# A change to a kernel

A Trainium2 kernel in raw Bass. Each change is traced through the code before it is run; then its result is given, and at the end why.

## The inputs

From the reference program:

~~~python
kernel_name = 'mk_flamingo_gated_d2_seqx_r4_b9a48d'
~~~

The reference program's inputs, by name, type and shape:

~~~text
x: float32 [16, 112, 256]
ctx_1024: float32 [16, 375, 256]
g_xattn: float32 [2]
g_ffn: float32 [2]
L0_xattn_Wq: float32 [16, 256, 16]
L0_xattn_bq: float32 [16, 16]
L0_xattn_Wk: float32 [16, 256, 16]
L0_xattn_bk: float32 [16, 16]
L0_xattn_Wv: float32 [16, 256, 16]
L0_xattn_bv: float32 [16, 16]
L0_xattn_Wo: float32 [256, 256]
L0_xattn_bo: float32 [256]
L0_ffn_router_w: float32 [256, 14]
L0_ffn_rms_w: float32 [14, 256]
L0_ffn_w1: float32 [14, 256, 512]
L0_ffn_w2: float32 [14, 512, 256]
L0_ffn_rms_w_s: float32 [2, 256]
L0_ffn_w1_s: float32 [2, 256, 512]
L0_ffn_w2_s: float32 [2, 512, 256]
L1_xattn_Wq: float32 [256, 256]
L1_xattn_bq: float32 [256]
L1_xattn_Wk: float32 [256, 256]
L1_xattn_bk: float32 [256]
L1_xattn_Wv: float32 [256, 256]
L1_xattn_bv: float32 [256]
L1_xattn_Wo: float32 [256, 256]
L1_xattn_bo: float32 [256]
L1_ffn_router_w: float32 [4, 256]
L1_ffn_rn_g: float32 [256]
L1_ffn_rn_b: float32 [256]
L1_ffn_w1: float32 [4, 256, 512]
L1_ffn_ln_g: float32 [4, 512]
L1_ffn_ln_b: float32 [4, 512]
L1_ffn_w2: float32 [4, 512, 256]
L1_ffn_on_g: float32 [256]
L1_ffn_on_b: float32 [256]
~~~

## The kernel

This version passes the check below. Parts that the changes do not touch are left out, as marked.

~~~python
from contextlib import ExitStack
import concourse.bass as bass
from concourse import mybir
ALU = mybir.AluOpType
ACT = mybir.ActivationFunctionType
AX = mybir.AxisListType.X
F32 = mybir.dt.float32
BF16 = mybir.dt.bfloat16
U32 = mybir.dt.uint32
P = 128
B, T, D = 16, 112, 256
S, SC, C = 375, 3, 125
# ... lines 13 to 15 left out
GB = 4
# ... lines 17 to 20 left out
E0, E0S, E1 = 14, 2, 4
QW = 2 * T
LN_EPS = 1e-5
# ... lines 24 to 29 stand in the diff
    engine.wait_ge(sem, value)
def three_products(nc, out, left, right, first=True, last=True):
# ... lines 32 to 37 left out
class Core:
    def __init__(self, nc, ctx):
# ... lines 40 to 50 stand in the diff
        self.tg_f = self.sb("tg_f", [P, 2], F32)
        self.mv = self.sb("mv", [T, B, 2], F32)
        self.rstd = self.sb("rstd", [T, B], F32)
        self.gate = self.sb("gate", [T, 2, B], F32)
        self.pos = self.sb("pos", [T, 2, B], mybir.dt.int32)
        self.rstd2 = self.sb("rstd2", [T, B], F32)
        self.ps = ctx.enter_context(nc.psum_tensor("ps", [P, 8, 512], F32))
    def sb(self, name, shape, dt, ctx=None):
        return (ctx or self.ctx).enter_context(self.nc.sbuf_tensor(name, shape, dt))
    def sem(self, name):
# ... lines 61 to 69 stand in the diff
        self.b, self.half, self.odd = b, half, odd
def turn(b):
    return Turn(b, b // 2, b % 2)
class Ring(Turn):
    def __init__(self, quarter, slot):
        super().__init__(4 * quarter + slot, 2 * quarter + slot // 2, slot % 2)
# ... lines 76 to 82 stand in the diff
        JJ = P // (2 * DH)
# ... lines 84 to 105 left out
        oT = sb("oT", [P, T], F32)
# ... lines 107 to 113 stand in the diff
        psMX = k.ps[:, 4:6, :]
# ... lines 115 to 121 left out
        FILL = -(-NBLK // B)
# ... lines 123 to 128 left out
        first_q = [sem(f"qfirst{q}") for q in ("sp", "pool")]
# ... lines 130 to 135 left out
        rows = lambda g: slice(GB * g, GB * (g + 1))
# ... lines 137 to 140 left out
        one_set, ones_in, v_ones, passed, zero_set = sem("oneset"), sem("onesin"), sem("vones"), sem("passed"), sem("zeroset")
        ctx_in = [sem(f"ctxin{i}") for i in range(2)]
        a_full, a_hi, a_lo, y_full, y_used, y_st, y_var, act_q = (
            sem(s) for s in ("afull", "ahi", "alo", "yfull", "yused", "yst", "yvar", "actq"))
        k_sp, k_pool = ([sem(f"kin{q}{i}") for i in range(4)] for q in ("sp", "pool"))
# ... lines 146 to 166 left out
        def run(eng, emit):
# ... lines 168 to 170 left out
            with eng.Fori(0, 2) as i:
                for u in range(3, 7):
                    at = lambda r: Ring(i + (u + r) // 4, (u + r) % 4)
                    emit(at(-1), at(0), at(1), (at(3),), (at(4),), (at(5),))
            for b in range(11, B + 1):
                at = lambda r: ring(b + r) if b + r < B else None
# ... lines 177 to 194 left out
        def stack_queries(eng, batches, pieces, stacked):
# ... lines 196 to 202 stand in the diff
                    if not isinstance(l.b, int) or l.b >= 2:
                        sp.wait_ge(ctx_lo, l.b - 1)
                    sp.sem_inc(passed, 1)
                    sp.dma_start(ctxF[:, l.odd], a["ctxT"][bass.ds(l.b, 1)].rearrange("b (t p) s -> p (b t) s", p=P))\
# ... lines 207 to 239 left out
                def tokens(g):
                    sp.dma_start(k.xs[:, rows(g), :], a["x"][rows(g)].rearrange("b t d -> t b d")).then_inc(x_in[g], 16)
# ... lines 242 to 429 left out
            def _(act):
# ... lines 431 to 505 left out
                nc.scalar.activation(raw[:, 3], raw[:, 3], ACT.Copy, scale=k.tg_x[:, 0:1]).then_inc(wo_scaled, 1)
# ... lines 507 to 509 left out
                nc.scalar.activation(bo_b[:], bo_b[:], ACT.Copy, scale=k.tg_x[:T, 0:1]).then_inc(bo_scaled, 1)
# ... lines 511 to 515 left out
                def fill(b):
                    blocks = slice(FILL * b.b, min(FILL * (b.b + 1), NBLK)) if isinstance(b.b, int) else bass.ds(b.b * FILL, FILL)
                    count = blocks.stop - blocks.start if isinstance(b.b, int) else FILL
# ... lines 519 to 525 stand in the diff
                        act.wait_ge(zero_set, 1)
                    for s in range(NJ):
                        row, g = values_at(p, b, s)
                        if row is not None and s % 2 == 1:
                            act.wait_ge(pv_full, row.b * NH + g + 1)
                            at_least(act, o_full, row.b * NH + g)
                            nc.scalar.activation(oT[:], psPV, ACT.Copy).then_inc(o_copied, 1)
                        of, j = scores_at(p, b, s)
                        if of is not None:
                            act.wait_ge(st_full, of.b * NJ + j + 1)
                            at_least(act, pv_full, of.b * NH + j // 2 - 1)
                            nc.scalar.activation(Pf[:, j % PB], psST[:C, j % 2, :, 0:SC * T], ACT.Exp, scale=DH ** -0.5).then_inc(exp_done, 1)
# ... lines 538 to 547 left out
                        if b is not None and s == 6:
                            fill(b)
# ... lines 550 to 557 stand in the diff
                    pool.wait_ge(ctx_hi, row.b + 1)
                    nc.gpsimd.tensor_tensor(ctxL[:, row.odd], ctxF[:, row.odd], ctxH[:, row.odd], ALU.subtract).then_inc(ctx_lo, 1)
# ... lines 560 to 566 left out
                def emit(p, b, n, ws, x, l):
# ... lines 568 to 578 left out
                    elif b is not None and 8 <= b.b < 8 + NG:
# ... lines 580 to 582 left out
                        for r in range(GB * (b.b - 8), GB * (b.b - 7)):
                            nc.gpsimd.tensor_tensor(k.xs[:, r, :], k.xs[:, r, :], bo_b[:], ALU.add).then_inc(offset_done, 1)
# ... lines 585 to 588 left out
                pool.wait_ge(id_zero, 1)
# ... lines 590 to 596 stand in the diff
                low(1)
# ... lines 598 to 608 left out
                pool.wait_ge(k.filled, 16 * -(-NBLK // FILL))
                pool.wait_ge(offset_done, B)
            @block.vector
            def _(dve):
# ... lines 613 to 619 left out
                def normed(g):
                    dve.wait_ge(root_done, g + 1)
                    nc.vector.reciprocal(k.rstd[:, rows(g)], root[:, rows(g)]).then_inc(rstd_done, 1)
# ... lines 623 to 672 left out
                def finish(b, g):
# ... lines 674 to 676 left out
                    nc.vector.tensor_tensor(
                        attn[:, bass.ds(b.b, 1), g * QH * DH:(g + 1) * QH * DH].rearrange("p o (h d) -> p (o h) d", d=DH),
                        psO[:, :, 0:DH], rden[:, g % 2, :].unsqueeze(2).broadcast_to([T, QH, DH]), ALU.mult).then_inc(o_free, 1)
                def rows_low(g, t):
                    dve.wait_ge(a_hi, KD * g + t + 1)
                    nc.vector.scalar_tensor_tensor(aT[1][:, g % 2, t, :], psA(g, t), bias[:, 2, t:t + 1], aT[0][:, g % 2, t, :],
                                                   ALU.add, ALU.subtract).then_inc(a_lo, 1)
                def add_rows(n):
                    dve.wait_ge(y_full, n + 1)
                    nc.vector.tensor_tensor(k.xs[:, n, :], psY(n), k.xs[:, n, :], ALU.add).then_inc(y_used, 1)
                def row_moments(n):
                    dve.wait_ge(y_used, n + 1)
                    nc.vector.bn_stats(stats[:, n, :], k.xs[:, n, :]).then_inc(y_st, 1)
                def emit(p, b, n, ws, x, l):
# ... lines 691 to 693 left out
                    for s in range(NJ):
# ... lines 695 to 710 left out
                        if b is None and p is not None and s == 3:
# ... lines 712 to 717 stand in the diff
                for t in range(KD):
# ... lines 719 to 725 left out
                for r in range(B):
                    dve.wait_ge(y_st, r + 1)
                    nc.vector.bn_aggr(k.mv[:, r, :], stats[:, r, :]).then_inc(y_var, 1)
                dve.wait_ge(y_var, B)
def linker(engine, sem):
    count = [0]
    def link(ins):
        count[0] += 1
        ins.then_inc(sem, 1)
        engine.wait_ge(sem, count[0])
# ... lines 736 to 745 left out
def route(nc, k, name, router_dram, E, gate, eps, factor, ctx, rms=None, affine=None):
    EP = max(E, 8)
    sb = lambda n_, shape, dt: k.sb(f"{name}_r_{n_}", shape, dt, ctx)
    sem = lambda n_: k.sem(f"{name}_r_{n_}")
# ... lines 750 to 752 left out
    iota_i, iota = sb("iotai", [T, EP], mybir.dt.int32), sb("iota", [T, EP], F32)
# ... lines 754 to 756 left out
    ones = sb("ones", [P, T], F32)
    sums = sb("sums", [T, 2 * E], F32)
    r_in, iota_done, parts_done, sums_full, full, exp_ready, exp_done, step = (
# ... lines 760 to 766 stand in the diff
        @block.gpsimd
        def _(pool):
            nc.gpsimd.iota(iota_i[:], pattern=[[1, EP]], base=0, channel_multiplier=0).then_inc(iota_done, 1)
        @block.tensor
        def _(pe):
            pe.wait_ge(parts_done, 1)
            if affine:
                for t in range(KD):
                    last = nc.tensor.matmul(k.ps[:T, 1, 0:2 * E], ones[:], rt[:, t, :], start=t == 0, stop=t == KD - 1)
# ... lines 776 to 786 left out
        def _(dve):
            link = linker(dve, step)
            tt, ts = nc.vector.tensor_tensor, nc.vector.tensor_scalar
            dve.wait_ge(r_in, 16)
            dve.wait_ge(iota_done, 1)
            link(nc.vector.tensor_copy(iota[:], iota_i[:]))
            if affine:
                scale, offset, rstd = affine
# ... lines 795 to 864 left out
        self.scale = E0 + e if shared else e
# ... lines 866 to 872 left out
        self.block = u - 2 * SH if self.shared is None else None
# ... lines 874 to 877 left out
def l0_experts(nc, k, a, xd, yd, filled, ahead):
    with ExitStack() as ctx:
        sb = lambda name, shape, dt: k.sb("f0_" + name, shape, dt, ctx)
        sem = lambda name: k.sem("f0_" + name)
        E = E0
# ... lines 883 to 888 left out
        xg = sb("xg", [P, 3, D], F32)
# ... lines 890 to 892 left out
        yo = sb("yo", [P, 3, D], F32)
# ... lines 894 to 899 left out
        iota = sb("iota", [T, 2 * E + NBLK], F32)
# ... lines 901 to 905 left out
        top, gate = sb("top", [T, 2, B], F32), k.gate
        red, red2 = sb("red", [T, B], F32), sb("red2", [T, B], F32)
        cnt, nblk, incl, base = (sb(n_, [T, E], F32) for n_ in ("cnt", "nblk", "incl", "base"))
        cmp = yo[:T].rearrange("p i d -> p (i d)")
        ones_e = sb("ones", [T, E], F32)
        posf, pos = sb("posf", [T, 2, B], F32), k.pos
# ... lines 912 to 917 left out
        xg_in = [sem(f"xgin{i}") for i in range(3)]
        y_st = [sem(f"yst{i}") for i in range(3)]
        (rw_in, r_in, made, tri_done, w1_hi, w1_lo, w2_hi, w2_lo, eps_set, root_done, step, xn_dve,
         xn_act, x_full, x_hi, x_lo, rp_done, logits_done, exp_ready, exp_done, mb_done, rank_done, pos_done, bexp_done,
         scattered, t_full, t_hi, t_lo, up_full, act_done, h_hi, h_lo, y_full, y_out, ys_used, rms_done, ms_done, norm_done) = (
            sem(s) for s in ("rwin", "rin", "made", "tri", "w1hi", "w1lo", "w2hi", "w2lo", "epsset", "root",
# ... lines 924 to 953 left out
        def shared_before(u):
# ... lines 955 to 961 stand in the diff
                sp.dma_start(rw[:, E0:, :], a["F0_rms_w_s"]).then_inc(rw_in, 16)
# ... lines 963 to 976 left out
                for b in range(NBLK + XG_AHEAD):
                    if b < NBLK:
                        if b >= 3:
                            sp.wait_ge(t_full, b - 2)
                        sp.dma_start(xg[:, b % 3, :], xd[b * P:(b + 1) * P, :]).then_inc(xg_in[b % 3], 16)
                    d = b - XG_AHEAD
                    if d >= 0:
                        sp.wait_ge(y_out, d + 1)
                        sp.dma_start(yd[d * P:(d + 1) * P, :], yo[:, d % 3, :]).then_inc(y_st[d % 3], 16)
                for i in range(3):
                    sp.wait_ge(y_st[i], 16 * len(range(i, NBLK, 3)))
            @block.gpsimd
            def _(pool):
                nc.gpsimd.iota(iota_i[:, 0:E], pattern=[[-1, E]], base=E, channel_multiplier=0).then_inc(made, 1)
                nc.gpsimd.iota(iota_i[:, E:2 * E], pattern=[[P, E]], base=0, channel_multiplier=0).then_inc(made, 1)
                nc.gpsimd.iota(iota_i[:, 2 * E:], pattern=[[1, NBLK]], base=0, channel_multiplier=0).then_inc(made, 1)
                nc.gpsimd.memset(tri[:], 1.0).then_inc(tri_done, 1)
                pool.wait_ge(tri_done, 1)
                nc.gpsimd.affine_select(out=tri[:], in_=tri[:], compare_op=ALU.is_gt, fill=0.0, base=0,
                                        pattern=[[1, T]], channel_multiplier=-1).then_inc(tri_done, 1)
# ... lines 997 to 1035 left out
            def _(pe):
# ... lines 1037 to 1085 left out
                def up(s):
                    pe.wait_ge(w1_lo, s.shared + 1)
                    weights = lambda i, t, m: w1[i][:, SLOTS_S[s.shared], t, m * P:(m + 1) * P]
                    at = 2 * s.part * T
# ... lines 1090 to 1143 left out
            def _(act):
# ... lines 1145 to 1149 left out
                for b in range(0, B, GB):
                    nc.scalar.activation(k.xn[:, b, :], k.xs[:, b, :], ACT.Identity, bias=nmean[:, b:b + 1],
                                         scale=sc[:, b:b + 1]).then_inc(xn_act, 1)
# ... lines 1153 to 1214 left out
            def _(dve):
                link = linker(dve, step)
                tt, ts, stt = nc.vector.tensor_tensor, nc.vector.tensor_scalar, nc.vector.scalar_tensor_tensor
# ... lines 1218 to 1293 left out
                def place():
# ... lines 1295 to 1302 left out
                    at = cmp[:, E * E:E * E + 2 * B * E].rearrange("p (i b e) -> p i b e", i=2, b=B)
# ... lines 1304 to 1328 left out
                def add_shared(s):
                    dve.wait_ge(y_full, s.u + 1)
                    for q in range(2):
                        b = 2 * s.part + q
                        at_least(dve, ys_used, B * s.shared)
                        stt(k.xs[:, b, :], k.ps[:T, 4 + s.odd, q * D:(q + 1) * D], k.tg_f[:T, 0:1], k.xs[:, b, :],
                            ALU.mult, ALU.add).then_inc(ys_used, 1)
# ... lines 1336 to 1338 left out
                for s in range(-2, UNITS):
# ... lines 1340 to 1356 left out
                    if 0 <= s < len(LOADS) - FIRST_LOADS:
                        l = LOADS[FIRST_LOADS + s]
                        split1(l)
                        if LOW_POOL <= l.n < len(LOADS) - 1:
# ... lines 1361 to 1369 stand in the diff
        self.w1 = [sb(f"w1{p}", [P, E1, KD, HID], BF16) for p in ("hi", "lo")]
        self.w2 = [sb(f"w2{p}", [P, E1, HM, D], BF16) for p in ("hi", "lo")]
        self.ln = sb("ln", [P, 2, E1, HM], F32)
        self.on = sb("on", [T, 2, D], F32)
        self.offset = sb("offset", [T, E1], F32)
        self.logits = sb("logits", [T, B, E1], F32)
        self.gate = sb("gate", [T, 2, B], F32)
        self.pos = sb("pos", [T, 2, B], mybir.dt.int32)
        self.bexp = sb("bexp", [1, 2, NB1], mybir.dt.int32)
        self.trib = sb("trib", [T, 2, T], BF16)
        self.order, self.ones = sb("order", [T, E1], F32), sb("ones", [T, E1], F32)
        self.iota = sb("iota", [T, MOST + NB1], F32)
# ... lines 1382 to 1384 left out
        self.at = sb("at", [T, 2, HB, E1], F32)
# ... lines 1386 to 1389 left out
        self.nblk, self.incl, self.base = (sb(n, [T, E1], F32) for n in ("nblk", "incl", "base"))
# ... lines 1391 to 1416 left out
def gates(nc, f, link):
    ts = nc.vector.tensor_scalar
# ... lines 1419 to 1422 left out
    link(nc.vector.scalar_tensor_tensor(f.total[:], f.total[:], L1_GATE_EPS, f.sum[:], ALU.mult, ALU.add))
    link(ts(f.total[:], f.total[:], 1.0, None, ALU.add))
    link(nc.vector.reciprocal(f.gate[:, 0, :], f.total[:]))
    return nc.vector.tensor_tensor(f.gate[:, 1, :], f.gate[:, 0, :], f.sum[:], ALU.mult)
def bases(nc, f, link, h):
    tt, ts = nc.vector.tensor_tensor, nc.vector.tensor_scalar
    link(tt(f.grid[:], f.rank[:, HB, :].unsqueeze(2).broadcast_to([T, E1, MOST]),
            f.iota[:, 0:MOST].unsqueeze(1).broadcast_to([T, E1, MOST]), ALU.is_gt))
# ... lines 1431 to 1437 stand in the diff
    for i in range(2):
        link(tt(f.at[:, i], f.pick[:, h, i], f.tmp[:], ALU.mult))
    link(nc.vector.reduce_sum(f.posf[:], f.at[:], AX))
    return nc.vector.tensor_copy(f.pos[:, :, f.half(h)], f.posf[:])
def block_experts(nc, f, link, h):
    link(nc.vector.tensor_tensor(f.of[:], f.iota[0:1, MOST:].unsqueeze(2).broadcast_to([1, NB1, E1]),
                                 f.incl[0:1].unsqueeze(1).broadcast_to([1, NB1, E1]), ALU.is_ge))
    link(nc.vector.reduce_sum(f.bexf[:], f.of[:], AX))
    return nc.vector.tensor_scalar(f.bexp[:, h, :], f.bexf[:], float(E1 - 1), None, ALU.min)
# ... lines 1447 to 1449 left out
        last = nc.tensor.matmul(rank[:, d:, :], f.trib[:, 1, :], f.Mb[:, 0:HB + 1 - d, :], start=False, stop=d == HB)
    return last
def l1_attention(nc, k, a, yd, xd, f1, ahead):
    with ExitStack() as ctx:
        sb = lambda name, shape, dt: k.sb("a1_" + name, shape, dt, ctx)
        sem = lambda name: k.sem("a1_" + name)
# ... lines 1456 to 1468 left out
        yg = sb("yg", [T, 2, B, D], F32)
# ... lines 1470 to 1489 left out
        ones = sb("ones", [P, T], F32)
# ... lines 1491 to 1493 left out
        r_in, vec_in, rt_done, rp_done, off_full, off_done, w_hi, w_lo, log_full, log_done, on_done = (
# ... lines 1495 to 1500 stand in the diff
        SPLIT_FROM, LOW_FROM = 3, 4
# ... lines 1502 to 1505 left out
        yg_in = [sem(f"ygin{b}") for b in range(B)]
# ... lines 1507 to 1523 left out
        cols = lambda p: slice(2 * p * T, 2 * (p + 1) * T)
# ... lines 1525 to 1531 stand in the diff
                    if b >= CT:
# ... lines 1533 to 1553 left out
            def _(pool):
                def gather(b):
                    for i in range(2):
                        nc.gpsimd.indirect_dma_start(
                            out=yg[:, i, b, :], out_offset=None, in_=yd,
                            in_offset=bass.IndirectOffsetOnAxis(k.pos[:, i, b:b + 1], 0),
                            bounds_check=NBLK * P - 1, oob_is_err=True).then_inc(yg_in[b], 16)
                def scatter(i, b):
                    nc.gpsimd.indirect_dma_start(
                        out=xd, out_offset=bass.IndirectOffsetOnAxis(f1.pos[:, i, b:b + 1], 0),
                        in_=k.xn[:, b, :], in_offset=None, bounds_check=NBLK * P - 1, oob_is_err=True).then_inc(k.dispatched, 16)
# ... lines 1565 to 1575 left out
                rows = [(i, b) for b in range(HB) for i in range(2)]
                for i in range(FIRST, LAST):
# ... lines 1578 to 1590 left out
                    if batch(b):
# ... lines 1592 to 1594 left out
                        nc.gpsimd.tensor_tensor(k.xs[:, b, :], k.xs[:, b, :], cb[:], ALU.add).then_inc(cb_done, 1)
                        if b:
                            low_context(b)
# ... lines 1598 to 1603 stand in the diff
                                                pattern=[[1, T]], channel_multiplier=-1).then_inc(tri_done, 1)
                    if i == AGAIN:
# ... lines 1606 to 1608 left out
                    if i in SCATTERS:
                        if i == SCATTER:
                            pool.wait_ge(pos_done, 1)
                        for _ in range(SCATTERS[i]):
                            scatter(*rows.pop(0))
# ... lines 1614 to 1746 left out
            def _(act):
                def normed(b, rstd, nm, ready, done):
                    act.wait_ge(ready, b // 2 + 1)
                    nc.scalar.activation(k.xn[:, b, :], k.xs[:, b, :], ACT.Identity, bias=nm[:, b:b + 1],
                                         scale=rstd[:, b:b + 1]).then_inc(done, 1)
# ... lines 1752 to 1820 left out
            def _(dve):
                tt, ts, stt = nc.vector.tensor_tensor, nc.vector.tensor_scalar, nc.vector.scalar_tensor_tensor
# ... lines 1823 to 1876 left out
                for i in range(FIRST, LAST):
# ... lines 1878 to 1919 left out
                    if batch(i + 1):
# ... lines 1921 to 1926 left out
                        stt(k.xs[:, b, :], k.ps[:T, Y2, :D], k.tg_x[:T, 1:2], k.xs[:, b, :], ALU.mult, ALU.add).then_inc(y2_used, 1)
# ... lines 1928 to 1941 left out
                    if batch(i - 1):
# ... lines 1943 to 1946 left out
                        stt(k.xs[:, b, :], k.ps[:T, Y1, :D], rden[:, b:b + 1], k.xs[:, b, :], ALU.mult, ALU.add).then_inc(y1_used, 1)
# ... lines 1948 to 1951 left out
                        if b % 2 == 1:
                            p = b // 2
                            dve.wait_ge(var3_done, b + 1)
                            ts(v3[:, two(p)], mv3[:, two(p), 1], LN_EPS, None, ALU.add).then_inc(v3_ready, 1)
# ... lines 1956 to 1958 left out
                        x_low((i - 4) // 2, X3, xt3_hi, xt3_lo)
# ... lines 1960 to 1966 stand in the diff
                        nc.vector.memset(f1.trib[:, 1, :], 1.0).then_inc(made, 1)
                        nc.vector.memset(f1.Mb[:, HB, :], 0.0).then_inc(made, 1)
# ... lines 1969 to 1974 stand in the diff
                        block_experts(nc, f1, link, 0).then_inc(pos_done, 1)
                    if i == 8:
                        dve.wait_ge(vec_in, 64)
                        ts(f1.on[:], f1.on[:], k.tg_f[:T, 1:2], None, ALU.mult).then_inc(on_done, 1)
# ... lines 1979 to 1992 stand in the diff
        warm = sb("warm", [P, 1], F32)
        z = sb("z", [P, 2, HID], F32)
# ... lines 1995 to 2001 stand in the diff
        xg_in, y_st = [sem(f"xgin{i}") for i in range(RING)], [sem(f"yst{i}") for i in range(3)]
        yg_in = [sem(f"ygin{b}") for b in range(B)]
        (eps_set, x_full, x_hi, x_lo, up_full, st_done, var_done, std_done, rstd_done, shift_done, z_done, t_full, relu_done,
         r_hi, r_lo, y_full, y_out, exp_ready, exp_done, mb_done, rank_done, rank_read, pos_done, bexp_done, step,
         gates_done, beta_done, first_done, sum_done, fst_done, fvar_done, fstd_done, frstd_done, scale_done, x_done, stored, warmed) = (
            sem(s) for s in ("epsset", "xfull", "xhi", "xlo", "upfull", "st", "var", "std", "rstd", "shift", "z", "tfull",
                             "relu", "rhi", "rlo", "yfull", "yout", "expready", "exp", "mb", "rankdone", "rankread", "pos",
                             "bexp", "step", "gates", "beta", "first", "sum", "fst", "fvar", "fstd", "frstd", "scale",
                             "x", "stored", "warmed"))
        rank = k.ps[:T, 5, D:D + (HB + 1) * E1].rearrange("p (b e) -> p b e", e=E1)
# ... lines 2012 to 2023 stand in the diff
                    sp.wait_ge(x_done, j + 1)
                    sp.dma_start(a["out"][j], k.xs[:, j, :]).then_inc(stored, 16)
                late = list(range(B))
                for b in range(BLOCKS + AHEAD):
                    if b < BLOCKS:
                        if b % NB1 == 0:
# ... lines 2030 to 2042 stand in the diff
            @block.tensor
            def _(pe):
                expert = {}
                def expert_of(s):
                    return pe.value_load(f1.bexp[0:1, s // NB1, s % NB1:s % NB1 + 1], min_val=0, max_val=E1 - 1)
                def turned(g):
                    pe.wait_ge(xg_in[g % RING], 16 * (g // RING + 1))
# ... lines 2050 to 2094 left out
            def _(act):
                act.wait_ge(eps_set, 1)
                def x_high(g):
                    act.wait_ge(x_full, g + 1)
                    at_least(act, up_full, g - 1)
                    nc.scalar.activation(xgT[0][:, g % 2], k.ps[:, 6 + g % 2, 0:KD * P].rearrange("p (t n) -> p t n", t=KD),
                                         ACT.Copy).then_inc(x_hi, 1)
# ... lines 2102 to 2105 left out
                def relu(t, e, chunks):
                    for i in chunks:
                        nc.scalar.activation(rf[:, t % 2, i, :], k.ps[:, 2 + t % 2, i * P:(i + 1) * P], ACT.Relu,
                                             bias=ln[:, 1, bass.ds(e, 1), i], scale=ln[:, 0, bass.ds(e, 1), i]).then_inc(relu_done, 1)
                def normed(s):
                    act.wait_ge(shift_done, s + 1)
                    at_least(act, t_full, s - 1)
                    nc.scalar.activation(z[:, s % 2, :], k.ps[:, s % 2, :], ACT.Identity, bias=shift[:, s % 2:s % 2 + 1],
                                         scale=rstd[:, s % 2:s % 2 + 1]).then_inc(z_done, 1)
# ... lines 2115 to 2122 stand in the diff
                act.wait_ge(exp_ready, 1)
                nc.scalar.activation(f1.EX[:], f1.L[:], ACT.Exp).then_inc(exp_done, 1)
                nc.scalar.activation(warm[:], eps[:, 0:1], ACT.Sqrt).then_inc(warmed, 1)
                for n in STEPS:
                    g, s, t = (block_at(n + d) for d in (2, 0, -1))
                    if t is not None:
                        if t == NB1:
                            act.wait_ge(bexp_done, 1)
                        e = act.value_load(f1.bexp[0:1, t // NB1, t % NB1:t % NB1 + 1], min_val=0, max_val=E1 - 1)
# ... lines 2132 to 2146 left out
                for j in range(HB, B + 1):
                    if j < B:
                        first(j)
                    if j > HB:
# ... lines 2151 to 2172 stand in the diff
                for n in STEPS:
                    t = block_at(n - 1)
                    if t is not None:
# ... lines 2176 to 2196 stand in the diff
                tt, ts, stt = nc.vector.tensor_tensor, nc.vector.tensor_scalar, nc.vector.scalar_tensor_tensor
                nc.vector.memset(eps[:], LN_EPS).then_inc(eps_set, 1)
                def x_low(g):
# ... lines 2200 to 2205 stand in the diff
                    at_least(dve, std_done, s - 1)
# ... lines 2207 to 2212 left out
                    stt(shift[:, s % 2:s % 2 + 1], mv[:, s % 2, 0:1], -1.0, rstd[:, s % 2:s % 2 + 1],
                        ALU.mult, ALU.mult).then_inc(shift_done, 1)
                def high(t):
                    dve.wait_ge(relu_done, HM * t + HM)
                    at_least(dve, y_full, t - 1)
# ... lines 2218 to 2230 stand in the diff
                    nc.vector.bn_aggr(fmv[:, j, :], fstats[:, j, :]).then_inc(fvar_done, 1)
                def finish(j):
                    dve.wait_ge(fvar_done, j + 1)
                    stt(acc[:, j, :], acc[:, j, :], fmv[:, j, 0:1], on[:, 0, :], ALU.subtract, ALU.mult).then_inc(scale_done, 1)
# ... lines 2235 to 2239 left out
                    stt(k.xs[:, j, :], acc[:, j, :], frstd[:, j:j + 1], k.xs[:, j, :], ALU.mult, ALU.add).then_inc(x_done, 1)
# ... lines 2241 to 2244 left out
                for n in STEPS:
                    g, s, t, m = (block_at(n + d) for d in (2, 0, -1, -2))
# ... lines 2247 to 2253 left out
                    if m is not None:
# ... lines 2255 to 2260 stand in the diff
                        dve.wait_ge(gates_done, 1)
# ... lines 2262 to 2270 left out
                for j in range(HB, B + 1):
                    if j < B:
                        combine(j)
                    if j > HB:
# ... lines 2275 to 2281 stand in the diff
            sp.wait_ge(stored, 16)
def build(nc, a, out, stages=4):
    a = dict(a, out=out)
    with ExitStack() as ctx:
# ... lines 2286 to 2292 stand in the diff
            l0_experts(nc, k, a, xd, yd, k.filled, ahead)
            k.release()
        if stages >= 3:
            ahead.features(k, ctx, "a1_cT")
            f1 = Ready(nc, k, ctx)
# ... lines 2298 to 2305 stand in the diff
    import numpy as np
# ... lines 2307 to 2342 left out
~~~

## The check

Each version is built for the chip and then run in the instruction-level simulator with its race detector on. The run must end, and the outputs must be finite and agree with the reference within bounds. A version can fail by a data race, a semaphore race, a deadlock, NaN or inf, wrong values, a read of memory that it has not written, or a refusal by the build. The simulator fills memory that was never written with NaN and refuses most reads of bytes that still belong to an earlier tile.

## Change 1, to the kernel above

~~~diff
--- before.py
+++ after.py
@@ -24,6 +24,10 @@
 RMS_EPS = 1.1920929e-07
 L0_GATE_EPS, L1_GATE_EPS = 1e-9, 1e-8
 NBLK = (2 * N - E0 - (2 * N - E0) % P) // P + E0
+HB = B // 2
+NB1 = (2 * HB * T - E1 - (2 * HB * T - E1) % P) // P + E1
+MOST = -(-HB * T // P)
+SPARE = 2 * HB * T
 def at_least(engine, sem, value):
     if isinstance(value, int) and value <= 0:
         return
@@ -40,11 +44,13 @@
         self.nc, self.ctx = nc, ctx
         self.sems = []
         self.xs = self.sb("xs", [T, B, D], F32)
-        self.xn = self.sb("xn", [T, B, D], F32)
+        self.xn_wide = self.sb("xn", [T, B, D + 1], F32)
+        self.xn = self.xn_wide[:, :, 0:D]
         self.xT = [self.sb(f"xT_{p}", [P, KD, N], BF16) for p in ("hi", "lo")]
         self.ident = self.sb("ident", [P, P], F32)
         self.filled = nc.alloc_semaphore(name="filled")
         self.dispatched = nc.alloc_semaphore(name="dispatched")
+        self.rows_filled = nc.alloc_semaphore(name="rows_filled")
         self.g_x = self.sb("g_x", [P, 2], F32)
         self.g_f = self.sb("g_f", [P, 2], F32)
         self.tg_x = self.sb("tg_x", [P, 2], F32)
@@ -61,9 +67,8 @@
         self.sems.append(self.nc.alloc_semaphore(name=name))
         return self.sems[-1]
     def release(self):
-        self.nc.all_engine_barrier()
         self.nc.clear_and_free_semaphores(self.sems)
-        self.nc.all_engine_barrier()
+        self.nc.all_engine_barrier(sem_only=True)
         self.sems = []
 class Turn:
     def __init__(self, b, half, odd):
@@ -76,7 +81,7 @@
         self.quarter, self.slot = quarter, slot
 def ring(b):
     return Ring(b // 4, b % 4)
-def l0_attention(nc, k, a, xd):
+def l0_attention(nc, k, a, xd, xw):
     with ExitStack() as ctx:
         sb = lambda name, shape, dt: k.sb("a0_" + name, shape, dt, ctx)
         sem = lambda name: k.sem("a0_" + name)
@@ -107,7 +112,10 @@
         rden = sb("rden", [T, 2, QH], F32)
         attn = k.xn
         aT = [sb(f"aT_{p}", [P, 2, KD, GT], BF16) for p in ("hi", "lo")]
-        zero = sb("zero", [P, D], F32)
+        blank = sb("blank", [P, D + 1], F32)
+        zero = blank[:, 0:D]
+        spare = sb("spare", [P, 1], mybir.dt.int32)
+        spare_made, spare_set = k.sem("a0_sparemade"), k.sem("a0_spareset")
         ONES = 200
         one = sb("one", [4 * KD * JJ * S // ONES, ONES], BF16)
         psST = k.ps[:, 0:4, :].rearrange("p (u h) n -> p u h n", u=2)
@@ -196,7 +204,7 @@
             for jj, h, i, part in pieces:
                 eng.dma_start(stkQ[SIDE * h + DH * i:SIDE * h + DH * (i + 1), jj, batches],
                               QS[2 * DH * jj + DH * h:2 * DH * jj + DH * (h + 1), part, batches]).then_inc(stacked, 16)
-        with nc.Block() as block:
+        with nc.Block(no_gpsimd_drain=True) as block:
             @block.sync
             def _(sp):
                 def load(l):
@@ -519,7 +527,7 @@
                     if count <= 0:
                         return
                     act.dma_start(xd.rearrange("(n p) d -> p n d", p=P)[:, blocks, :],
-                                  zero[:].unsqueeze(1).broadcast_to([P, count, D])).then_inc(k.filled, 16)
+                                  zero.unsqueeze(1).broadcast_to([P, count, D])).then_inc(k.filled, 16)
                 def emit(p, b, n, ws, x, l):
                     if b is not None and isinstance(b.b, int) and b.b == 0:
                         act.wait_ge(w_lo, 4)
@@ -550,8 +558,12 @@
                         for row in x[0:1] if s == 1 else x[1:] if s == 4 else ():
                             cast(row)
                 run(act, emit)
+                act.wait_ge(spare_set, 1)
+                act.dma_start(xw.rearrange("(n p) d -> p n d", p=P),
+                              blank[:].unsqueeze(1).broadcast_to([P, NB1, D + 1])).then_inc(k.rows_filled, 16)
                 for t in range(KD):
                     rows_high(LAST, t)
+                act.wait_ge(k.rows_filled, 16)
             @block.gpsimd
             def _(pool):
                 def low_context(row):
@@ -590,7 +602,8 @@
                 nc.gpsimd.affine_select(out=k.ident[:], in_=k.ident[:], compare_op=ALU.not_equal, fill=1.0,
                                         base=0, pattern=[[-1, P]], channel_multiplier=1).then_inc(id_done, 1)
                 nc.gpsimd.memset(V[:], 0.0).then_inc(v_zero, 1)
-                nc.gpsimd.memset(zero[:], 0.0).then_inc(zero_set, 1)
+                nc.gpsimd.memset(blank[:], 0.0).then_inc(zero_set, 1)
+                nc.gpsimd.iota(spare[:], pattern=[[1, 1]], base=SPARE, channel_multiplier=1).then_inc(spare_made, 1)
                 pool.wait_ge(v_zero, 1)
                 nc.gpsimd.memset(V[:, :, :, :, DH], 1.0).then_inc(v_ones, 1)
                 low(0)
@@ -712,6 +725,9 @@
                             for r in range(3):
                                 row_moments(r)
                 run(dve, emit)
+                dve.wait_ge(spare_made, 1)
+                dve.wait_ge(zero_set, 1)
+                nc.vector.tensor_copy(blank[:, D:], spare[:]).then_inc(spare_set, 1)
                 done = 3
                 for r in range(done, done + 4):
                     row_moments(r)
@@ -760,7 +776,7 @@
         sem(s) for s in ("in", "iota", "parts", "sumsfull", "full", "expready", "exp", "step"))
     over = lambda ap: ap.unsqueeze(2).broadcast_to([T, B, EP])
     logits = k.ps[:T, 0, 0:B * E].rearrange("p (b e) -> p b e", e=E)
-    with nc.Block() as block:
+    with nc.Block(no_gpsimd_drain=True) as block:
         @block.sync
         def _(sp):
             sp.dma_start(raw[:], router_dram).then_inc(r_in, 16)
@@ -955,7 +971,7 @@
             return min(max(0, u), 2 * SH)
         def blocks_before(u):
             return max(0, u - 2 * SH)
-        with nc.Block() as block:
+        with nc.Block(no_gpsimd_drain=True) as block:
             @block.sync
             def _(sp):
                 sp.dma_start(rw[:, 0:E0, :], a["F0_rms_w"]).then_inc(rw_in, 16)
@@ -1361,9 +1377,6 @@
                             split2(l)
                         if l.n == len(LOADS) - 1:
                             last2(l)
-HB = B // 2
-NB1 = (2 * HB * T - E1 - (2 * HB * T - E1) % P) // P + E1
-MOST = -(-HB * T // P)
 class Ready:
     def __init__(self, nc, k, ctx):
         sb = lambda name, shape, dt: k.sb("f1_" + name, shape, dt, ctx)
@@ -1431,7 +1444,7 @@
     link(nc.vector.reduce_sum(f.nblk[:], f.grid[:], AX))
     link(nc.vector.tensor_tensor_scan(f.incl[:], f.ones[:], f.nblk[:], 0.0, ALU.mult, ALU.add))
     link(tt(f.base[:], f.incl[:], f.nblk[:], ALU.subtract))
-    link(ts(f.base[:], f.base[:], float(P), float(h * NB1 * P), ALU.mult, ALU.add))
+    link(ts(f.base[:], f.base[:], float(P), None, ALU.mult))
 def places(nc, f, link, h):
     tt = nc.vector.tensor_tensor
     link(tt(f.tmp[:], f.rank[:, 0:HB, :], f.over_b(f.base[:]), ALU.add))
@@ -1495,6 +1508,7 @@
             sem(s) for s in ("rin", "vecin", "rtdone", "rpdone", "offfull", "offdone", "whi", "wlo", "logfull", "logdone", "ondone"))
         tri = sb("tri", [T, T], F32)
         iota_i = sb("iotai", [T, MOST + NB1], mybir.dt.int32)
+        row_i = sb("rowi", [T, HB], mybir.dt.int32)
         rank = k.ps[:T, Y2, 288:288 + (HB + 1) * E1].rearrange("p (b e) -> p b e", e=E1)
         (tri_done, iota_done, made, d_step, mb_done, rank_done, rank_read, pos_done) = (
             sem(s) for s in ("tri", "iota", "made", "dstep", "mb", "rank", "rankread", "pos"))
@@ -1525,7 +1539,7 @@
         two = lambda p: slice(2 * p, 2 * p + 2)
         in_pair = lambda b: slice((b % 2) * T, (b % 2 + 1) * T)
         ps_pair = lambda bank: k.ps[:, bank, 0:KD * 2 * T].rearrange("p (t q) -> p t q", t=KD)
-        with nc.Block() as block:
+        with nc.Block(no_gpsimd_drain=True) as block:
             @block.sync
             def _(sp):
                 def load(b):
@@ -1598,6 +1612,7 @@
                     if i == 1:
                         nc.gpsimd.iota(iota_i[:, 0:MOST], pattern=[[P, MOST]], base=0, channel_multiplier=0).then_inc(iota_done, 1)
                         nc.gpsimd.iota(iota_i[:, MOST:], pattern=[[1, NB1]], base=0, channel_multiplier=0).then_inc(iota_done, 1)
+                        nc.gpsimd.iota(row_i[:], pattern=[[2 * T, HB]], base=0, channel_multiplier=2).then_inc(iota_done, 1)
                         nc.gpsimd.memset(tri[:], 1.0).then_inc(tri_done, 1)
                         pool.wait_ge(tri_done, 1)
                         nc.gpsimd.affine_select(out=tri[:], in_=tri[:], compare_op=ALU.is_gt, fill=0.0, base=0,
@@ -1960,7 +1975,7 @@
                     if i == 2:
                         router()
                     if i == 4:
-                        dve.wait_ge(iota_done, 2)
+                        dve.wait_ge(iota_done, 3)
                         nc.vector.tensor_copy(f1.iota[:], iota_i[:]).then_inc(made, 1)
                         dve.wait_ge(tri_done, 2)
                         nc.vector.tensor_copy(f1.trib[:, 0, :], tri[:]).then_inc(made, 1)
@@ -1969,6 +1984,7 @@
                         nc.vector.memset(f1.ones[:], 1.0).then_inc(made, 1)
                         for e in range(E1):
                             nc.vector.memset(f1.order[:, e:e + 1], float(E1 - e)).then_inc(made, 1)
+                        nc.vector.tensor_copy(k.xn_wide[:, HB:, D], row_i[:]).then_inc(made, 1)
                     if i == RANK:
                         places(nc, f1, link, 0).then_inc(pos_done, 1)
                     if i == RANK + 1:
@@ -1979,14 +1995,17 @@
                 dve.wait_ge(log_full, NP)
                 nc.vector.tensor_copy(f1.logits[:, f1.half(1)], logits[:, f1.half(1), :]).then_inc(log_done, 1)
                 dve.wait_ge(log_done, 2)
-def l1_experts(nc, k, a, f1, xd, yd):
+def l1_experts(nc, k, a, f1, xd, yd, xw, yt):
     with ExitStack() as ctx:
         sb = lambda name, shape, dt: k.sb("f1_" + name, shape, dt, ctx)
         sem = lambda name: k.sem("f1_" + name)
         w1, w2, ln, on = f1.w1, f1.w2, f1.ln, f1.on
         BLOCKS = 2 * NB1
         RING, AHEAD = 4, 6
-        xg = sb("xg", [P, RING, D], F32)
+        xg = sb("xg", [P, RING, D + 1], F32)
+        rows_of = sb("rowsof", [P, NB1], mybir.dt.int32)
+        rows_read, second_rows = sem("rowsread"), sem("secondrows")
+        y_sent = [sem(f"ysent{i}") for i in range(3)]
         xgT = [sb(f"xgT{p}", [P, 2, KD, P], BF16) for p in ("hi", "lo")]
         stats, mv = sb("stats", [P, 2, 6], F32), sb("mv", [P, 2, 2], F32)
         std, rstd, shift, eps = (sb(n, [P, 2], F32) for n in ("std", "rstd", "shift", "eps"))
@@ -1995,7 +2014,7 @@
         rf = sb("rf", [P, 2, HM, P], F32)
         rh, rl = sb("rh", [P, 2, HM, P], BF16), sb("rl", [P, 2, HM, P], BF16)
         yo = sb("yo", [P, 3, D], F32)
-        yg = sb("yg", [T, 2, B, D], F32)
+        yg = sb("yg", [T, B, 2, D], F32)
         acc = sb("acc", [T, B, D], F32)
         fstats, fmv = sb("fstats", [T, B, 6], F32), sb("fmv", [T, B, 2], F32)
         fstd, frstd = sb("fstd", [T, B], F32), sb("frstd", [T, B], F32)
@@ -2012,12 +2031,13 @@
         block_at = lambda n: n if 0 <= n < BLOCKS else None
         STEPS = range(-2, BLOCKS + 5)
         GATES, RANK, PLACE, SCATTER = 0, 1, 2, 3
-        GATHER, COMBINE = NB1 + 4, NB1 + 6
-        gathers_of = lambda n: (n - GATHER) // 2 if n >= GATHER and (n - GATHER) % 2 == 0 and (n - GATHER) // 2 < HB else None
+        GATHER, COMBINE = NB1 + 4, NB1 + 7
         first_of = lambda n: (n - COMBINE) // 2 if n >= COMBINE and (n - COMBINE) % 2 == 0 and (n - COMBINE) // 2 < HB else None
         second_of = lambda n: first_of(n - 1)
-        STORE = NB1 + 11
-        with nc.Block() as block:
+        STORE = NB1 + 12
+        gathered = lambda j: 32 if j < HB else 16
+        sent = lambda i, end: len([m for m in range(NB1, end) if m % 3 == i])
+        with nc.Block(no_gpsimd_drain=True) as block:
             @block.sync
             def _(sp):
                 def store(j):
@@ -2030,13 +2050,22 @@
                             sp.wait_ge(k.dispatched, 16 * 2 * HB * (b // NB1 + 1))
                         if b >= RING:
                             sp.wait_ge(x_full, b - RING + 1)
-                        sp.dma_start(xg[:, b % RING, :], xd[b * P:(b + 1) * P, :]).then_inc(xg_in[b % RING], 16)
+                        at_least(sp, rows_read, b - RING - NB1 + 1)
+                        if b < NB1:
+                            sp.dma_start(xg[:, b % RING, 0:D], xd[b * P:(b + 1) * P, :]).then_inc(xg_in[b % RING], 16)
+                        else:
+                            sp.dma_start(xg[:, b % RING, :], xw[(b - NB1) * P:(b - NB1 + 1) * P, :]).then_inc(xg_in[b % RING], 16)
                     d = b - AHEAD
-                    if d >= 0:
+                    if 0 <= d < NB1:
                         sp.wait_ge(y_out, d + 1)
                         sp.dma_start(yd[d * P:(d + 1) * P, :], yo[:, d % 3, :]).then_inc(y_st[d % 3], 16)
                     if b >= STORE and (b - STORE) % 2 == 0:
                         store(late.pop(0))
+                for i in range(3):
+                    sp.wait_ge(y_sent[i], 16 * sent(i, BLOCKS))
+                for j in range(HB, B):
+                    at = 2 * T * (j - HB)
+                    sp.dma_start(yg[:, j], yt[at:at + 2 * T, :].rearrange("(t i) d -> t i d", i=2)).then_inc(yg_in[j], 16)
                 for j in late:
                     store(j)
                 sp.wait_ge(stored, 16 * B)
@@ -2115,8 +2144,8 @@
                 def first(j):
                     if j == 0:
                         act.wait_ge(gates_done, 1)
-                    act.wait_ge(yg_in[j], 32)
-                    nc.scalar.activation(acc[:, j, :], yg[:, 0, j, :], ACT.Copy, scale=f1.gate[:, 0, j:j + 1]).then_inc(first_done, 1)
+                    act.wait_ge(yg_in[j], gathered(j))
+                    nc.scalar.activation(acc[:, j, :], yg[:, j, 0, :], ACT.Copy, scale=f1.gate[:, 0, j:j + 1]).then_inc(first_done, 1)
                 def last_deviation(j):
                     act.wait_ge(fvar_done, j + 1)
                     nc.scalar.activation(fstd[:, j:j + 1], fmv[:, j, 1:2], ACT.Sqrt, bias=eps[:T, 0:1]).then_inc(fstd_done, 1)
@@ -2151,22 +2180,27 @@
                         last_deviation(j - 1)
             @block.gpsimd
             def _(pool):
-                rows = [(i, b) for b in range(HB, B) for i in range(2)]
+                rows = [(i, b) for i in range(2) for b in range(HB, B)]
                 def low(t):
                     pool.wait_ge(r_hi, t + 1)
                     at_least(pool, y_full, t - 1)
                     nc.gpsimd.tensor_tensor(rl[:, t % 2], rf[:, t % 2], rh[:, t % 2], ALU.subtract).then_inc(r_lo, 1)
                 def scatter(i, b):
                     nc.gpsimd.indirect_dma_start(
-                        out=xd, out_offset=bass.IndirectOffsetOnAxis(f1.pos[:, i, b:b + 1], 0),
-                        in_=k.xn[:, b, :], in_offset=None, bounds_check=NBLK * P - 1, oob_is_err=True).then_inc(k.dispatched, 16)
-                def gather(j):
-                    written = NB1 if j < HB else BLOCKS
-                    for i in range(2):
-                        nc.gpsimd.indirect_dma_start(
-                            out=yg[:, i, j, :], out_offset=None, in_=yd[0:written * P, :],
-                            in_offset=bass.IndirectOffsetOnAxis(f1.pos[:, i, j:j + 1], 0),
-                            bounds_check=written * P - 1, oob_is_err=True).then_inc(yg_in[j], 16)
+                        out=xw, out_offset=bass.IndirectOffsetOnAxis(f1.pos[:, i, b:b + 1], 0),
+                        in_=k.xn_wide[:, b, :], in_offset=None, bounds_check=NB1 * P - 1, oob_is_err=True)\
+                        .then_inc(k.dispatched, 16)
+                def gather(j, i):
+                    nc.gpsimd.indirect_dma_start(
+                        out=yg[:, j, i, :], out_offset=None, in_=yd,
+                        in_offset=bass.IndirectOffsetOnAxis(f1.pos[:, i, j:j + 1], 0),
+                        bounds_check=NB1 * P - 1, oob_is_err=True).then_inc(yg_in[j], 16)
+                def send(m):
+                    pool.wait_ge(y_out, m + 1)
+                    pool.wait_ge(rows_read, m - NB1 + 1)
+                    nc.gpsimd.indirect_dma_start(
+                        out=yt, out_offset=bass.IndirectOffsetOnAxis(rows_of[:, m - NB1:m - NB1 + 1], 0),
+                        in_=yo[:, m % 3, :], in_offset=None, bounds_check=SPARE + P - 1, oob_is_err=True).then_inc(y_sent[m % 3], 16)
                 def add_beta(j):
                     nc.gpsimd.tensor_tensor(k.xs[:, j, :], k.xs[:, j, :], on[:, 1, :], ALU.add).then_inc(beta_done, 1)
                 plain = list(range(B))
@@ -2176,21 +2210,24 @@
                         low(t)
                     if n == SCATTER:
                         pool.wait_ge(pos_done, 1)
+                    if len(rows) == HB:
+                        pool.wait_ge(k.rows_filled, 16)
+                        pool.wait_ge(k.dispatched, 16 * 3 * HB)
+                        nc.gpsimd.tensor_tensor(k.xn_wide[:, HB:, D], k.xn_wide[:, HB:, D], f1.ones[:, 0:1].broadcast_to([T, HB]), ALU.add).then_inc(second_rows, 1)
+                        pool.wait_ge(second_rows, 1)
                     if n >= SCATTER and rows:
                         scatter(*rows.pop(0))
                         scatter(*rows.pop(0))
                     elif plain and n >= 1:
                         add_beta(plain.pop(0))
-                    if gathers_of(n) is not None:
-                        j = gathers_of(n)
-                        if j == 0:
+                    if 0 <= n - GATHER < 2 * HB:
+                        if n == GATHER:
                             for i in range(3):
                                 pool.wait_ge(y_st[i], 16 * len(range(i, NB1, 3)))
-                        gather(j)
-                for i in range(3):
-                    pool.wait_ge(y_st[i], 16 * len(range(i, BLOCKS, 3)))
-                for j in range(HB, B):
-                    gather(j)
+                        gather((n - GATHER) // 2, (n - GATHER) % 2)
+                    m = block_at(n - 2)
+                    if m is not None and m >= NB1:
+                        send(m)
             @block.vector
             def _(dve):
                 link = linker(dve, step)
@@ -2200,6 +2237,9 @@
                     dve.wait_ge(x_hi, g + 1)
                     tt(xgT[1][:, g % 2], k.ps[:, 6 + g % 2, 0:KD * P].rearrange("p (t n) -> p t n", t=KD), xgT[0][:, g % 2],
                        ALU.subtract).then_inc(x_lo, 1)
+                def row_numbers(g):
+                    dve.wait_ge(xg_in[g % RING], 16 * (g // RING + 1))
+                    nc.vector.tensor_copy(rows_of[:, g - NB1:g - NB1 + 1], xg[:, g % RING, D:]).then_inc(rows_read, 1)
                 def moments(s):
                     dve.wait_ge(up_full, s + 1)
                     nc.vector.bn_stats(stats[:, s % 2, :], k.ps[:, s % 2, :]).then_inc(st_done, 1)
@@ -2218,13 +2258,15 @@
                     nc.vector.tensor_copy(rh[:, t % 2], rf[:, t % 2]).then_inc(r_hi, 1)
                 def out(m):
                     dve.wait_ge(y_full, m + 1)
-                    if m >= 3:
+                    if 3 <= m < NB1 + 3:
                         dve.wait_ge(y_st[m % 3], 16 * (m // 3))
+                    elif m >= 3:
+                        dve.wait_ge(y_sent[m % 3], 16 * sent(m % 3, m - 2))
                     nc.vector.tensor_copy(yo[:, m % 3, :], k.ps[:, 4 + m % 2, 0:D]).then_inc(y_out, 1)
                 def combine(j):
-                    dve.wait_ge(yg_in[j], 32)
+                    dve.wait_ge(yg_in[j], gathered(j))
                     dve.wait_ge(first_done, j + 1)
-                    stt(acc[:, j, :], yg[:, 1, j, :], f1.gate[:, 1, j:j + 1], acc[:, j, :], ALU.mult, ALU.add).then_inc(sum_done, 1)
+                    stt(acc[:, j, :], yg[:, j, 1, :], f1.gate[:, 1, j:j + 1], acc[:, j, :], ALU.mult, ALU.add).then_inc(sum_done, 1)
                     dve.wait_ge(sum_done, j + 1)
                     nc.vector.bn_stats(fstats[:, j, :], acc[:, j, :]).then_inc(fst_done, 1)
                     dve.wait_ge(fst_done, j + 1)
@@ -2255,6 +2297,8 @@
                         out(m)
                     if g is not None:
                         x_low(g)
+                        if g >= NB1:
+                            row_numbers(g)
                     if n == GATES:
                         dve.wait_ge(exp_done, 1)
                         gates(nc, f1, link).then_inc(gates_done, 1)
@@ -2275,7 +2319,7 @@
                         finish(j - 1)
 def store(nc, k, out):
     stored = k.sem("stored")
-    with nc.Block() as block:
+    with nc.Block(no_gpsimd_drain=True) as block:
         @block.sync
         def _(sp):
             sp.dma_start(out.rearrange("b t d -> t b d"), k.xs[:]).then_inc(stored, 16)
@@ -2286,7 +2330,8 @@
         k = Core(nc, ctx)
         xd = nc.dram_tensor("f0_xd", (NBLK * P, D), F32, kind="Internal").ap()
         yd = nc.dram_tensor("f0_yd", (NBLK * P, D), F32, kind="Internal").ap()
-        l0_attention(nc, k, a, xd)
+        xw = nc.dram_tensor("f1_xw", (NB1 * P, D + 1), F32, kind="Internal").ap()
+        l0_attention(nc, k, a, xd, xw)
         k.release()
         ahead = Ahead(nc, k, ctx)
         if stages >= 2:
@@ -2298,8 +2343,9 @@
             l1_attention(nc, k, a, yd, xd, f1, ahead)
             k.release()
         if stages >= 4:
-            y1 = nc.dram_tensor("f1_yd", (2 * NB1 * P, D), F32, kind="Internal").ap()
-            l1_experts(nc, k, a, f1, xd, y1)
+            y1 = nc.dram_tensor("f1_yd", (NB1 * P, D), F32, kind="Internal").ap()
+            yt = nc.dram_tensor("f1_yt", (SPARE + P, D), F32, kind="Internal").ap()
+            l1_experts(nc, k, a, f1, xd, y1, xw, yt)
         else:
             store(nc, k, out)
 def kernel(**inputs):
~~~

### Trace

1. The hunks in order.
 - Constants `HB`, `NB1`, `MOST` move up; `SPARE = 2 * HB * T` is new.
 - `Core`: `xn_wide` [T,B,D+1], `xn` a view of it, new semaphore `rows_filled`.
 - `release`: one barrier is dropped, the other becomes `sem_only=True`.
 - `l0_attention`: `blank` replaces `zero`; `spare`, `spare_made`, `spare_set`; a fill of `xw`; `no_gpsimd_drain=True` on this and the other Blocks.
 - `bases`: the offset `h * NB1 * P` goes.
 - `l1_attention`: `row_i`, a third `iota_done`, a write into column D of `xn_wide`, one more `made`.
 - `l1_experts`: wider `xg`, `rows_of`, `rows_read`, `second_rows`, `y_sent`; `yg` reordered; `GATHER`, `COMBINE`, `STORE`; the sp loop, its tail, `send`, scatter order, `out`, `row_numbers`.
 - `build`: DRAM tensors `xw`, `yt`, and a smaller `y1`.

2. Constants. HB = 8 and 2·HB·T = 1792. 1792 − 4 = 1788, 1788 % 128 = 124, 1664/128 = 13, so NB1 = 13 + 4 = 17 and BLOCKS = 34. SPARE = 1792. STEPS is `range(-2, BLOCKS + 5)`, so n runs from −2 to 38.

3. Who writes the fill of `xw`? Pool memsets all of `blank`, and iota gives `spare[p]` = 1792 + p. dve waits `spare_made` and `zero_set`, then copies into column D. act waits `spare_set`, sends the DMA, and waits `rows_filled` 16 inside the same Block. The earlier `xd` fills read only columns 0:D, so the late column write touches none of their bytes. The second-half scatters come two Blocks later, so their order after the fill follows through act's own wait.

4. Row numbers. `row_i` = 2T·c + 2t, copied after `iota_done` 3 into `xn_wide[:, HB:, D]`. The act writes of `xn` stop at column D. The tail reads `yt[at:at + 2T]` with `at = 2 * T * (j - HB)` as `(t i) d`, which is row 2T(j−HB) + 2t + i. For i = 0 that is the stored number; for i = 1 Pool adds `f1.ones`, memset to 1.0 in `l1_attention`. Largest real row is 1791 and largest padding row 1919 = SPARE + P − 1, so the bound fits. The tenth `made` follows the other nine on one dve queue, so a wait for nine still covers the first nine.

5. Is the add safe against scatters still reading column D? At `len(rows) == HB` Pool waits `dispatched` ≥ 16·24 = 384. That is 16 first-half scatters and 8 second-half ones with i = 0, all issued before. The add raises `second_rows`, and Pool waits it before the i = 1 scatters. The Trainium skill's GPSIMD page warns that Pool order alone does not order its cores; the wait covers it.

6. Can sp's wait for 256 on `dispatched` at b = 0 be met by second-half scatters, now that the drain is off? The second half starts at n = 3. At n = 1 Pool runs `low(0)`, which waits `r_hi`; that needs block 0's relu, hence `xg_in`, hence sp's load issued after its wait. No second-half increment can precede that wait. Closed.

7. Ring `xg`. For b = 21 sp waits `rows_read` ≥ 1, block 17, the slot's former tenant; for b = 33 it waits 13, block 29. `row_numbers(17)` waits `xg_in[1]` ≥ 80, after loads 1, 5, 9, 13, 17. The next load into that slot cannot start before this read is counted.

8. Ring `yo`. m = 17, 18, 19 wait `y_st` 80, 96, 96, for stores 14, 15, 16. m = 20 waits `y_sent[2]` ≥ 16·`sent(2, 18)` = 16, for m = 17. m = 33 waits `sent(0, 31)` = 5, for 18, 21, 24, 27, 30. Sends run at n = 19 to 35, 17 in all, and the sp tail waits for all 17. Pool's wait at n = 21 for 17 `y_st` stores needs sp at b = 22, which needs `rows_read` 2, dve at n = 16. No cycle here.

9. Gathers of the first half run at n = 21 to 36: j = (n − 21)//2, i the remainder. All sixteen fit in STEPS. j = 7 is complete after n = 36.

10. Combine and finish. `COMBINE = NB1 + 7` = 24, formerly 23. `first_of(n)` = j at n = 24 + 2j, so j = 7 at n = 38. `second_of(n)` is `first_of(n - 1)`, so j = 7 needs n = 39. Does STEPS reach it? It ends at 38. `second_of(38)` is `first_of(37)`; 37 − 24 = 13 is odd, hence None. `second_of` therefore yields j = 0 to 6 only. With the old 23, j = 7 fell on n = 37 and its second on n = 38, exactly the last step.

11. Does the tail take up j = 7? On dve it is `for j in range(HB, B + 1)`, `if j < B: combine(j)`, `if j > HB:` then `finish(j - 1)`. The smallest argument is 8. On act the same loop calls `last_deviation(j - 1)` from 8 too. The in-loop calls through `second_of` stand in left-out lines; the names, the matching tail pair and the old exact fit show that they carry `last_deviation` and `finish`. The index 7 is in neither place.

12. Consequence. `finish` is the place that increments `x_done`, once per j. The counts become 7 in the loop and 8 in the tail, 15 in all. sp's `store(j)` has `sp.wait_ge(x_done, j + 1)`; for j = 15 that is 16, never reached. The hang may come earlier: `finish` would raise `scale_done` one time too few, so a count of j + 1 inside the tail `finish` would already stall at j = 8; those lines are left out. On either path sp, which also waits `stored` for 16·B, never ends.

13. Could sp instead read unfinished data first? `store(7)` waits `x_done` 8, which only the tail's `finish(8)` could supply. That would let a store of batch 7 go before its finish, yet still leave store(15) without its count. The run cannot end on any schedule.

14. Remaining places. `release` without its first barrier and the undrained Blocks rest on what a Block's end does, which is not printed; no unwaited Pool DMA is plain in the printed lines except the `dispatched` ones closed in step 6. `y1` at 17·128 rows matches positions without the half offset. Growth in SBUF is some tens of bytes per tensor.

15. Weighing. The new row-number path and both rings close. The shift of `COMBINE` by one without a longer STEPS drops the second stage of j = 7, leaving `x_done` at 15 against a wait for 16. It is certain wherever `second_of` drives `finish`. The forecast is a hang.

Verdict before the run: it deadlocks (chance of passing: 6 in 100).

### Result

The version failed with a data race.

~~~text
RaceCondition: Single-core race (core 0)
WRITE(f1_yt) without proper synchronization with prior op WRITE(f1_yt) that updates f1_ysent2 to 96, but this WRITE only waited on f1_ysent2 >= 80 since its last clear or decrement (464 increments before that are not counted). Both are SDMA packets (numbered per (queue, engine) ring, over the whole run, in the order their producers registered them): prior is packet #435 on SWDGE queue 0 (qPoolDynamic) engine 1; current is packet #437 on SWDGE queue 0 (qPoolDynamic) engine 1: same ring (engine 1), but no packet from #435 up to (not including) #437 carries DMB or WB, and a bit on the later packe [cut]
Prior Instruction I-20707 :  PL DMACopy out=[dt.float32@f1_yt_set:[[256, 1920], [1, 256]]] in=[dt.float32@f1_yo_set+512:[[768, 128], [1, 256]], dt.int32@f1_rowsof_set+15:[[17, 128], [1, 1]], R[Pool_val_1919_20705]] queue=qPoolDynamic mode=Copy oob_is_err=True cce_op=AluOpType.bypass single_packet=False ant_dge_precooked=False  update:S[f1_ysent2]+=16
Current Instruction I-20715 :  PL DMACopy out=[dt.float32@f1_yt_set:[[256, 1920], [1, 256]]] in=[dt.float32@f1_yo_set:[[768, 128], [1, 256]], dt.int32@f1_rowsof_set+16:[[17, 128], [1, 1]], R[Pool_val_1919_20713]] queue=qPoolDynamic mode=Copy oob_is_err=True cce_op=AluOpType.bypass single_packet=False ant_dge_precooked=False  update:S[f1_ysent0]+=16
~~~

## Trying a fix

The message names two writes of `f1_yt`. The prior, with offsets at `rowsof` +15, is `send(32)`, raising `f1_ysent2` to 96 (17, 20, 23, 26, 29, 32). The current, at +16, is `send(33)`, knowing only 80. Every padding row p carries `SPARE + p`, whatever its block, so two blocks can write one `yt` row. `send` waits `y_out` and `rows_read`; the `yo` ring orders only blocks three or more apart. The change's new `send` set this off; step 8 checked the `yo` slots, not these shared rows. Each send must follow its predecessor's full completion, which one wait on Pool supplies without more spare rows. Separately, step 10's count holds: batch 7's second stage needs n = 39, so `STEPS` needs one more step.

~~~diff
--- before.py
+++ after.py
@@ -2030,5 +2030,5 @@
         rank = k.ps[:T, 5, D:D + (HB + 1) * E1].rearrange("p (b e) -> p b e", e=E1)
         block_at = lambda n: n if 0 <= n < BLOCKS else None
-        STEPS = range(-2, BLOCKS + 5)
+        STEPS = range(-2, BLOCKS + 6)
         GATES, RANK, PLACE, SCATTER = 0, 1, 2, 3
         GATHER, COMBINE = NB1 + 4, NB1 + 7
@@ -2199,4 +2199,5 @@
                     pool.wait_ge(y_out, m + 1)
                     pool.wait_ge(rows_read, m - NB1 + 1)
+                    at_least(pool, y_sent[(m - 1) % 3], 16 * sent((m - 1) % 3, m))
                     nc.gpsimd.indirect_dma_start(
                         out=yt, out_offset=bass.IndirectOffsetOnAxis(rows_of[:, m - NB1:m - NB1 + 1], 0),
~~~

Before `send(33)` Pool now waits `y_sent[2]` for 96, and the same formula links every earlier pair; `send(17)` gets zero and skips. A sent DMA needs nothing later from Pool, so the wait adds no cycle. The extra step makes `second_of(39)` give 7, while blocks, gathers and sends are all exhausted there. The remaining risk is a left-out use of `STEPS`, or a race at an undrained Block that the first message hid. A pass is likelier than not. Chance of passing: 77 in 100.

The patched version passed the check.

The run confirms that the two edits together pass; the patched version was not run on a chip. The wait on `y_sent` cures the reported fault by completion order. It gives up the overlap of neighbouring sends, also where their rows happen not to meet. Padding rows still repeat across blocks. The `STEPS` hunk was not run alone, and the cause's "Batch 7's second stage needs n = 39" rests on left-out calls of `second_of`.

## Why change 1 failed

Deciding rule, from the Trainium skill's DMA page: a DMA's writes are ordered against another's by its completion semaphore, not by the shared queue. Before the change each block was stored to its own rows of `yd`, so no two output DMAs met.

A chip loses nothing by this race: the tail reads only rows up to 1791, and within one send the indices differ by partition. The checker alone objects.

The trace in hindsight. Step 4 stopped too early. What it states of the bound is true, but it closed the padding with "largest padding row 1919 = SPARE + P − 1, so the bound fits", checking the bound but never asking whether two blocks carry the same number. 17 blocks hold 2176 slots for 1792 rows, so 384 slots are padding over only 128 spare rows: repeats are certain. Which rows blocks 32 and 33 share is not printed, since the message gives the whole of `f1_yt` as the target of both sends; their real rows differ, so only padding rows can meet. Step 15's "the new row-number path and both rings close" repeats the error. Step 3 also miscounts: the second-half scatters stand at least three Blocks after the fill, with those of `l0_experts` and `l1_attention` between; its conclusion is not touched by this.

The count in step 10 is right: `second_of` needs n = 39 for j = 7, and `STEPS` ended at 38. The hang of steps 11 and 12 follows if the left-out calls are as step 11 reads them. The patched version has `BLOCKS + 6`, so it lacks this gap, but no run showed the hang. Step 15 ranked it first, while `send(33)` is issued at n = 35, before the stall could come.

To carry over. When a scatter sends its padding slots to spare rows, list the target rows across all scatters that can be in flight together, not only their largest index against the bound. A row named by two scatters needs a completion wait or an explicit Pool drain between them, even if nobody reads it, to satisfy the race check.
